# Pre-norm attention plus top-2 MoE layer as one hand-synchronised kernel

A Trainium2 kernel in raw Bass, reviewed for correctness before it was run.

## The reference

~~~python
import numpy as np
import jax
import jax.numpy as jnp
def _softmax(x, axis=-1):
    return jax.nn.softmax(x, axis=axis)
def _gelu(x):
    return jax.nn.gelu(x, approximate=True)
def _silu(x):
    return jax.nn.silu(x)
def _sigmoid(x):
    return jax.nn.sigmoid(x)
def _layernorm(x, axis=-1, eps=1e-05):
    m = jnp.mean(x, axis=axis, keepdims=True)
    v = jnp.var(x, axis=axis, keepdims=True)
    return (x - m) / jnp.sqrt(v + eps)
def _scatter_add(tgt, idx, src, axis=0):
    return tgt.at[idx].add(src)
def _segment_sum(src, seg, n):
    return jax.ops.segment_sum(src, seg, n)
kernel_name = 'mk_seq_preln_d1_jaxref_r8_dae108'
def setup_inputs(seed: int=0):
    np.random.seed(seed)
    _w = jnp.asarray
    def _L0_attn_setup():
        import jax, jax.numpy as jnp
        import numpy as np
        HIDDEN = 512
        HEADS = 32
        D_K = HIDDEN // HEADS
        key = jax.random.key(seed)
        ks = jax.random.split(key, 5)
        scale = 1.0 / np.sqrt(HIDDEN)
        x = jax.random.normal(ks[0], (2, 256, HIDDEN), dtype=jnp.float32)
        w_q = jax.random.uniform(ks[1], (HIDDEN, HIDDEN), jnp.float32, -scale, scale)
        w_k = jax.random.uniform(ks[2], (HIDDEN, HIDDEN), jnp.float32, -scale, scale)
        w_v = jax.random.uniform(ks[3], (HIDDEN, HIDDEN), jnp.float32, -scale, scale)
        w_o = jax.random.uniform(ks[4], (HIDDEN, HIDDEN), jnp.float32, -scale, scale)
        return {'x': x, 'w_q': w_q, 'w_k': w_k, 'w_v': w_v, 'w_o': w_o}
    _L0_attn_in = _L0_attn_setup()
    def _L0_ffn_setup():
        import jax, jax.numpy as jnp
        import numpy as np
        H, F, E, K = (512, 800, 8, 2)
        B, S = (1, 64)
        key = jax.random.key(seed)
        k0, k1, k2, k3, k4 = jax.random.split(key, 5)
        x = jax.random.normal(k0, (B, S, H), dtype=jnp.float32)
        gate_w = jax.random.normal(k1, (E, H), dtype=jnp.float32) * 0.02
        w1 = jax.random.normal(k2, (E, F, H), dtype=jnp.float32) * 0.02
        w3 = jax.random.normal(k3, (E, F, H), dtype=jnp.float32) * 0.02
        w2 = jax.random.normal(k4, (E, H, F), dtype=jnp.float32) * 0.02
        return {'x': x, 'gate_w': gate_w, 'w1': w1, 'w2': w2, 'w3': w3}
    _L0_ffn_in = _L0_ffn_setup()
    _d = {'L0_attn_x': _L0_attn_in['x'], 'L0_attn_w_q': _L0_attn_in['w_q'], 'L0_attn_w_k': _L0_attn_in['w_k'], 'L0_attn_w_v': _L0_attn_in['w_v'], 'L0_attn_w_o': _L0_attn_in['w_o'], 'L0_ffn_gate_w': _L0_ffn_in['gate_w'], 'L0_ffn_w1': _L0_ffn_in['w1'], 'L0_ffn_w2': _L0_ffn_in['w2'], 'L0_ffn_w3': _L0_ffn_in['w3']}
    _x0 = _d['L0_attn_x']
    _d['L0_attn_x'] = jax.random.normal(jax.random.fold_in(jax.random.key(seed), 1), (2, 512, 512), dtype=_x0.dtype)
    del _x0
    return _d
def reference(L0_attn_x, L0_attn_w_q, L0_attn_w_k, L0_attn_w_v, L0_attn_w_o, L0_ffn_gate_w, L0_ffn_w1, L0_ffn_w2, L0_ffn_w3):
    def _L0_attn_ref(x, w_q, w_k, w_v, w_o):
        import jax, jax.numpy as jnp
        import numpy as np
        HIDDEN = 512
        HEADS = 32
        D_K = HIDDEN // HEADS
        B, S, _ = x.shape
        def proj(w):
            y = jnp.einsum('bsd,ed->bse', x, w)
            return y.reshape(B, S, HEADS, D_K).transpose(0, 2, 1, 3)
        q, k, v = (proj(w_q), proj(w_k), proj(w_v))
        scores = jnp.einsum('bhqd,bhkd->bhqk', q, k) / jnp.sqrt(jnp.float32(D_K))
        attn = jax.nn.softmax(scores, axis=-1)
        out = jnp.einsum('bhqk,bhkd->bhqd', attn, v)
        out = out.transpose(0, 2, 1, 3).reshape(B, S, HIDDEN)
        return jnp.einsum('bse,oe->bso', out, w_o)
    def _L0_ffn_ref(x, gate_w, w1, w2, w3):
        import jax, jax.numpy as jnp
        import numpy as np
        H, F, E, K = (512, 800, 8, 2)
        B, S = (1, 64)
        b, s, h = x.shape
        xt = x.reshape(-1, h)
        T = xt.shape[0]
        logits = xt @ gate_w.T
        probs = jax.nn.softmax(logits, axis=-1)
        top_vals, top_idx = jax.lax.top_k(probs, K)
        top_vals = top_vals / jnp.sum(top_vals, axis=-1, keepdims=True)
        w_full = jnp.zeros((T, E), dtype=xt.dtype).at[jnp.arange(T)[:, None], top_idx].add(top_vals)
        h1 = jnp.einsum('th,efh->tef', xt, w1)
        h3 = jnp.einsum('th,efh->tef', xt, w3)
        act = jax.nn.silu(h1) * h3
        expert_out = jnp.einsum('tef,ehf->teh', act, w2)
        y = jnp.einsum('te,teh->th', w_full, expert_out)
        return y.reshape(b, s, h)
    x = L0_attn_x
    x = x + _L0_attn_ref(_layernorm(x, axis=-1), L0_attn_w_q, L0_attn_w_k, L0_attn_w_v, L0_attn_w_o)
    x = x + _L0_ffn_ref(_layernorm(x, axis=-1), L0_ffn_gate_w, L0_ffn_w1, L0_ffn_w2, L0_ffn_w3)
    return x
_drawn_inputs = setup_inputs
def setup_inputs(seed=0):
    import zlib
    import numpy as np
    out = dict(_drawn_inputs(seed))
    spreads = {}
    factors = {'L0_attn_w_q': 5.831,
     'L0_attn_w_k': 4.907,
     'L0_attn_w_v': 3.023,
     'L0_attn_w_o': 3.0,
     'L0_ffn_gate_w': 3.956,
     'L0_ffn_w1': 3.502,
     'L0_ffn_w2': 3.421,
     'L0_ffn_w3': 3.413}
    for name, (base, spread) in spreads.items():
        noise = np.random.default_rng([zlib.crc32(name.encode()), seed]).standard_normal(out[name].shape)
        drawn = base * np.exp(spread * noise) if base else spread * noise
        out[name] = jnp.asarray(drawn.astype(out[name].dtype))
    for name, factor in factors.items():
        out[name] = (out[name] * factor).astype(out[name].dtype)
    return out
~~~

## The kernel

A first version; none has passed the check yet.

The kernel computes both layernorms, 32-head attention and an 8-expert top-2 feed-forward layer in one program, with every semaphore placed by hand. Attention scores use float32r matmuls on hi/lo splits stacked along the contraction axis, with the negated row maximum as a 49th row. Ones columns beside V give the softmax sums. Tokens are ranked by matmul, scattered into 23 expert-sorted tiles, run through double-buffered expert weights in a software pipeline, gathered back and combined.

~~~python
import concourse.bass as bass
from concourse import mybir
from contextlib import ExitStack
P = 128
B, S, HID = 2, 512, 512
NH, D = 32, 16
T = B * S
NT = T // P
TPB = S // P
HC = HID // P
E, F, TOPK = 8, 800, 2
FH = F // 2
FC = -(-F // P)
FTAIL = F - (FC - 1) * P
GH = 4
NG = B * NH // GH
UNITS = 8
PROD = 3
ROWS = PROD * D
RING = 4
MT = (T * TOPK - E) // P + E
EPS = 1e-5
def moe_layer(nc: bass.Bass, x, wq, wk, wv, wo, gw, w13, w2, w2t, out):
    f32, f32r, bf16 = mybir.dt.float32, mybir.dt.float32r, mybir.dt.bfloat16
    i32, u32 = mybir.dt.int32, mybir.dt.uint32
    ALU, ACT, AX = mybir.AluOpType, mybir.ActivationFunctionType, mybir.AxisListType
    xs_dram = nc.dram_tensor("xs_sorted", [MT * P, HID], f32, kind="Internal").ap()
    ys_dram = nc.dram_tensor("ys_sorted", [MT * P, HID], f32, kind="Internal").ap()
    ctx = ExitStack()
    with ctx:
        def sem(name):
            return ctx.enter_context(nc.semaphore(name))
        def sb(c, name, shape, dt=f32):
            return c.enter_context(nc.sbuf_tensor(name, shape, dt))
        ident = sb(ctx, "ident", [P, P])
        ones_b = sb(ctx, "ones_b", [P, P], bf16)
        before_b = sb(ctx, "before_b", [P, P], bf16)
        stats = sb(ctx, "stats", [P, NT, 6])
        aggr = sb(ctx, "aggr", [P, NT, 2])
        rstd = sb(ctx, "rstd", [P, NT])
        neg_max = sb(ctx, "neg_max", [P, 2, 4 * GH])
        max_rows = sb(ctx, "max_rows", [4 * GH, 2, P], f32r)
        q_hi = sb(ctx, "q_hi", [P, NT, S], f32r)
        q_lo = sb(ctx, "q_lo", [P, NT, S], f32r)
        k_hi = sb(ctx, "k_hi", [P, NT, S], f32r)
        k_lo = sb(ctx, "k_lo", [P, NT, S], f32r)
        o_all = q_hi[:, :, :].bitcast(f32)
        wo_sb = q_lo[:, 0:HC, :].bitcast(f32)
        gathered = [t[:, :, :].bitcast(f32) for t in (k_hi, k_lo)]
        att = ExitStack()
        qs = [sb(att, f"q_stack{r}", [P, 2, S], f32r) for r in range(RING)]
        ks = [sb(att, f"k_stack{r}", [P, 2, S], f32r) for r in range(RING)]
        v_ones = sb(att, "v_ones", [P, NT, NH, 2 * D])
        o_norm = sb(att, "o_norm", [P, 2, S])
        sums = sb(att, "sums", [P, S])
        pro = ExitStack()
        wq_sb = sb(pro, "wq_sb", [P, HC, HID])
        wk_sb = sb(pro, "wk_sb", [P, HC, HID])
        wv_sb = sb(pro, "wv_sb", [P, HC, HID])
        x_sb = sb(pro, "x_sb", [P, NT, HID])
        xn_sb = sb(pro, "xn_sb", [P, TPB, HID])
        xnT = sb(pro, "xnT", [P, HC, T])
        pro.close()
        probs_t = sb(att, "probs_t", [P, 2, GH, TPB, S])
        att.close()
        x1 = sb(ctx, "x1", [P, NT, HID])
        xn2 = sb(ctx, "xn2", [P, NT, HID])
        xn2T = sb(ctx, "xn2T", [P, 2, HC, P])
        gw_sb = sb(ctx, "gw_sb", [P, HC, E])
        w13_sb = [sb(ctx, f"w13_sb{r}", [P, HC, 2 * F]) for r in range(2)]
        w2_sb = [sb(ctx, f"w2_sb{r}", [P, FC, HID]) for r in range(2)]
        xg = sb(ctx, "xg", [P, 2, HID])
        xgT = sb(ctx, "xgT", [P, HC, P])
        gate = sb(ctx, "gate", [P, F])
        act = sb(ctx, "act", [P, F])
        actT = sb(ctx, "actT", [P, FC, P])
        y_sb = sb(ctx, "y_sb", [P, 2, HID])
        e_of = sb(ctx, "e_of", [P, NT, E])
        e_before = sb(ctx, "e_before", [P, E, E])
        tile_of = sb(ctx, "tile_of", [P, MT, E])
        lmax = sb(ctx, "lmax", [P, NT])
        lsh = sb(ctx, "lsh", [P, NT, E])
        pe_ = sb(ctx, "pe_", [P, NT, E])
        psums = sb(ctx, "psums", [P, NT])
        prec = sb(ctx, "prec", [P, NT])
        pr = sb(ctx, "pr", [P, NT, E])
        top = sb(ctx, "top", [P, NT, E])
        top_i = sb(ctx, "top_i", [P, NT, E], u32)
        top_f = sb(ctx, "top_f", [P, NT, E])
        wsum = sb(ctx, "wsum", [P, NT])
        wrec = sb(ctx, "wrec", [P, NT])
        wtok = sb(ctx, "wtok", [P, TOPK, NT])
        pick = sb(ctx, "pick", [P, TOPK, NT, E])
        picks = sb(ctx, "picks", [P, NT, E], bf16)
        n_i = sb(ctx, "n_i", [P, E], i32)
        c_i = sb(ctx, "c_i", [P, E], i32)
        c_f = sb(ctx, "c_f", [P, E])
        c_bef = sb(ctx, "c_bef", [P, E, E])
        first = sb(ctx, "first", [P, E])
        ends = sb(ctx, "ends", [P, E])
        slot_e = sb(ctx, "slot_e", [P, NT, E])
        slot_p = sb(ctx, "slot_p", [P, TOPK, NT, E])
        slot_f = sb(ctx, "slot_f", [P, TOPK, NT])
        slot_i = sb(ctx, "slot_i", [P, TOPK, NT], u32)
        passed = sb(ctx, "passed", [P, MT, E])
        tile_f = sb(ctx, "tile_f", [P, MT])
        tile_i = sb(ctx, "tile_i", [P, MT], i32)
        ps4 = ctx.enter_context(nc.psum_tensor("ps4", [P, 4, 512], f32))
        ps2 = ctx.enter_context(nc.psum_tensor("ps2", [P, 2, 512], f32))
        ps_o = ctx.enter_context(nc.psum_tensor("ps_o", [P, 512], f32))
        ps_m = ctx.enter_context(nc.psum_tensor("ps_m", [P, 512], f32))
        banks = [ps4[:, i, :] for i in range(4)] + [ps2[:, i, :] for i in range(2)] + [ps_o[:, :], ps_m[:, :]]
        NB = len(banks)
        s_x = [sem(f"s_x{b}") for b in range(B)]
        s_wq, s_wk, s_wv, s_wo, s_gw = (sem(n) for n in ("s_wq", "s_wk", "s_wv", "s_wo", "s_gw"))
        s_const = sem("s_const")
        s_dve = sem("s_dve")
        s_var, s_std = sem("s_var"), sem("s_std")
        s_xn = sem("s_xn")
        s_job = sem("s_job")
        s_ja = sem("s_ja")
        s_jd = sem("s_jd")
        s_stack = [sem(f"s_stack{r}") for r in range(RING)]
        s_row = [sem(f"s_row{r}") for r in range(RING)]
        s_sn = sem("s_sn")
        s_mx = sem("s_mx")
        s_mt = sem("s_mt")
        s_mr = sem("s_mr")
        s_st = sem("s_st")
        s_ex = sem("s_ex")
        s_pv = sem("s_pv")
        s_on = sem("s_on")
        s_oc = [sem(f"s_oc{r}") for r in range(2)]
        s_zero = sem("s_zero")
        s_zt = sem("s_zt")
        s_zs = sem("s_zs")
        s_op, s_res, s_xn2, s_t2, s_t2e, s_lg = (sem(n) for n in ("s_op", "s_res", "s_xn2", "s_t2", "s_t2e", "s_lg"))
        s_lsh, s_lex, s_pick, s_rank, s_slot = (sem(n) for n in ("s_lsh", "s_lex", "s_pick", "s_rank", "s_slot"))
        s_scat = sem("s_scat")
        s_w13 = [sem(f"s_w13_{r}") for r in range(2)]
        s_w2 = [sem(f"s_w2_{r}") for r in range(2)]
        s_xg = [sem(f"s_xg{r}") for r in range(2)]
        s_l1, s_l2, s_xt, s_at = (sem(n) for n in ("s_l1", "s_l2", "s_xt", "s_at"))
        s_xe, s_ae, s_ad, s_silu, s_act, s_ye = (sem(n) for n in ("s_xe", "s_ae", "s_ad", "s_silu", "s_act", "s_ye"))
        s_ys = [sem(f"s_ys{r}") for r in range(2)]
        s_g = [sem(f"s_g{n}") for n in range(2)]
        s_half, s_fin, s_out = sem("s_half"), sem("s_fin"), sem("s_out")
        jobs = []
        for b in range(B):
            jobs += [("t", b, i) for i in range(TPB)]
            jobs += [(kind, b, i) for kind in "qk" for i in range(HC)]
            jobs += [("v", b, i) for i in range(TPB)]
        n_of = {j: n for n, j in enumerate(jobs)}
        a_count = [n + 1 for n in range(len(jobs))]
        d_count, c = [], 0
        for j in jobs:
            c += j[0] in "qk"
            d_count.append(c)
        def job_read(eng, n):
            if jobs[n][0] in "qk":
                eng.wait_ge(s_jd, d_count[n])
            eng.wait_ge(s_ja, a_count[n])
        def head_at(g, j):
            return 64 * (j % 2), j // 2
        def scores_at(u2):
            j, qt = divmod(u2, TPB)
            return j, qt, (j % 2) * 8 + (j // 2) * TPB + qt
        block = ctx.enter_context(nc.Block())
        @block.sync
        def _(sp):
            x_t = x.rearrange("(n p) h -> p n h", p=P)
            sp.dma_start(x_sb[:, 0:TPB, :], x_t[:, 0:TPB, :]).then_inc(s_x[0], 16)
            sp.dma_start(wq_sb[:, :, :], wq.rearrange("p (c e) -> p c e", c=HC)).then_inc(s_wq, 16)
            sp.dma_start(wk_sb[:, :, :], wk.rearrange("p (c e) -> p c e", c=HC)).then_inc(s_wk, 16)
            sp.dma_start(x_sb[:, TPB:NT, :], x_t[:, TPB:NT, :]).then_inc(s_x[1], 16)
            sp.dma_start(wv_sb[:, :, :], wv.rearrange("p (c e) -> p c e", c=HC)).then_inc(s_wv, 16)
            sp.wait_ge(s_const, 5)
            for s in range(-3, NG + 1):
                g = s + 3
                if g < NG:
                    b, r = g // 8, g % RING
                    if s >= 1:
                        sp.wait_ge(s_st, UNITS * s)
                    h0, slot = 64 * (g % 2), g // 2
                    last = jobs[n_of[("k", b, (g // 2) % HC)]]
                    sp.wait_ge(s_jd, d_count[n_of[last]])
                    for par in range(2):
                        for part, (qsrc, ksrc) in enumerate(((q_hi, k_hi), (q_lo, k_hi), (q_hi, k_lo))):
                            for p in range(2):
                                lo = h0 + 32 * par + D * p
                                dst = slice(64 * par + D * part, 64 * par + D * (part + 1))
                                sp.dma_start(qs[r][dst, p, :].bitcast(f32), qsrc[lo:lo + D, slot, :].bitcast(f32)).then_inc(s_stack[r], 16)
                                sp.dma_start(ks[r][dst, p, :].bitcast(f32), ksrc[lo:lo + D, slot, :].bitcast(f32)).then_inc(s_stack[r], 16)
                g = s + 2
                if 0 <= g < NG:
                    r = g % RING
                    sp.wait_ge(s_mr, g + 1)
                    for par in range(2):
                        row = 64 * par + ROWS
                        sp.dma_start(qs[r][row:row + 1, :, :].bitcast(f32).rearrange("a p (t c) -> a (p t) c", c=P),
                                     max_rows[8 * par:8 * par + 8, g % 2, :].bitcast(f32)).then_inc(s_row[r], 16)
                g = s - 1
                if g >= 0:
                    sp.wait_ge(s_on, g + 1)
                    for j in range(GH):
                        lo = 64 * (g % 2) + D * j
                        sp.dma_start(o_all[lo:lo + D, g // 2, :],
                                     o_norm[32 * j:32 * j + D, g % 2, :]).then_inc(s_oc[g % 2], 16)
                if g == 8:
                    sp.dma_start(wo_sb, wo.rearrange("p (c e) -> p c e", c=HC)).then_inc(s_wo, 16)
            sp.wait_ge(s_pv, NG)
            sp.wait_ge(s_on, NG)
            sp.dma_start(x1[:, :, :], x_t).then_inc(s_x[0], 16)
            sp.dma_start(gw_sb[:, :, :], gw.rearrange("p (c e) -> p c e", c=HC)).then_inc(s_gw, 16)
            sp.wait_ge(s_slot, 1)
            def loads(i, r):
                e = sp.value_load(tile_i[0:1, bass.ds(i, 1)], min_val=0, max_val=E - 1)
                sp.dma_start(xg[:, r, :], xs_dram[bass.ds(i * P, P), :]).then_inc(s_xg[r], 16)
                sp.dma_start(w13_sb[r][:, :, :].rearrange("p c f -> p (c f)"),
                             w13[bass.ds(e, 1), :, :].rearrange("a p n -> (a p) n")).then_inc(s_w13[r], 16)
                return e
            def loads2(e, r):
                sp.dma_start(w2_sb[r][:, 0:FC - 1, :].rearrange("p c f -> p (c f)"),
                             w2[bass.ds(e, 1), :, :].rearrange("a p n -> (a p) n")).then_inc(s_w2[r], 16)
                sp.dma_start(w2_sb[r][0:FTAIL, FC - 1, :],
                             w2t[bass.ds(e, 1), :, :].rearrange("a p n -> (a p) n")).then_inc(s_w2[r], 16)
            def store(i, r):
                sp.wait_ge(s_ye, i + 1)
                sp.dma_start(ys_dram[bass.ds(i * P, P), :], y_sb[:, r, :]).then_inc(s_ys[r], 16)
            sp.wait_ge(s_scat, 16 * NT * TOPK)
            for i in range(2):
                loads2(loads(i, i), i)
            def step(i, r):
                sp.wait_ge(s_l1, i + 1)
                e = loads(i + 2, r)
                sp.wait_ge(s_l2, i + 1)
                loads2(e, r)
                store(i, r)
            with sp.Fori(0, (MT - 3) // 2) as m:
                step(2 * m, 0)
                step(2 * m + 1, 1)
            i = MT - 3
            step(i, i % 2)
            for i in (MT - 2, MT - 1):
                store(i, i % 2)
            for t in range(NT):
                sp.wait_ge(s_fin, t + 1)
                sp.dma_start(out[t * P:(t + 1) * P, :], x1[:, t, :]).then_inc(s_out, 16)
            sp.wait_ge(s_out, 16 * NT)
        @block.gpsimd
        def _(pool):
            pool.memset(ident[:, :], 0.0).then_inc(s_zero, 1)
            pool.memset(before_b[:, :], 1.0).then_inc(s_zero, 1)
            pool.wait_ge(s_zero, 2)
            pool.affine_select(out=ident[:, :], in_=ident[:, :], compare_op=ALU.not_equal, fill=1.0,
                               base=0, pattern=[[-1, P]], channel_multiplier=1).then_inc(s_const, 1)
            pool.affine_select(out=before_b[:, :], in_=before_b[:, :], compare_op=ALU.is_gt, fill=0.0,
                               base=0, pattern=[[1, P]], channel_multiplier=-1).then_inc(s_const, 1)
            pool.memset(ones_b[:, :], 1.0).then_inc(s_const, 1)
            pool.memset(v_ones[:, :, :, D:2 * D], 1.0).then_inc(s_const, 1)
            for r in range(RING):
                last = pool.memset(ks[r][:, :, :].bitcast(f32), 1.0)
            last.then_inc(s_const, 1)
            pool.wait_ge(s_pv, NG)
            pool.wait_ge(s_on, NG)
            pool.memset(w13_sb[0][:, :, :], 0.0).then_inc(s_zt, 1)
            pool.iota(e_of[:, :, :], pattern=[[0, NT], [1, E]], base=0, channel_multiplier=0,
                      allow_small_or_imprecise_dtypes=True).then_inc(s_const, 1)
            pool.iota(tile_of[:, :, :], pattern=[[1, MT], [0, E]], base=0, channel_multiplier=0,
                      allow_small_or_imprecise_dtypes=True).then_inc(s_const, 1)
            pool.memset(e_before[:, :, :], 1.0).then_inc(s_zt, 1)
            pool.wait_ge(s_zt, 2)
            pool.affine_select(out=e_before[:, :, :], in_=e_before[:, :, :], compare_op=ALU.is_gt, fill=0.0,
                               base=0, pattern=[[1, E], [-1, E]], channel_multiplier=0).then_inc(s_const, 1)
            xs_t = xs_dram.rearrange("(n p) h -> p n h", p=P)
            zeros = w13_sb[0][:, :, :].rearrange("p c f -> p (c f)")
            n0 = 0
            while n0 < MT:
                n = min(12, MT - n0)
                pool.dma_start(xs_t[:, n0:n0 + n, :],
                               zeros[:, 0:n * HID].rearrange("p (n h) -> p n h", n=n)).then_inc(s_zs, 16)
                n0 += n
            pool.wait_ge(s_zs, 16 * 2)
            pool.wait_ge(s_slot, 1)
            for t in range(NT):
                for k in range(TOPK):
                    pool.indirect_dma_start(
                        out=xs_dram[:, :], out_offset=bass.IndirectOffsetOnAxis(ap=slot_i[:, k, t:t + 1], axis=0),
                        in_=xn2[:, t, :], in_offset=None).then_inc(s_scat, 16)
            for r in range(2):
                pool.wait_ge(s_ys[r], 16 * ((MT + 1 - r) // 2))
            for t in range(NT):
                for k in range(TOPK):
                    pool.indirect_dma_start(
                        out=gathered[k][:, t, :], out_offset=None, in_=ys_dram[:, :],
                        in_offset=bass.IndirectOffsetOnAxis(ap=slot_i[:, k, t:t + 1], axis=0)).then_inc(s_g[k], 16)
        @block.tensor
        def _(pe):
            pe.wait_ge(s_const, 5)
            for n, (kind, b, i) in enumerate(jobs):
                if n >= NB:
                    job_read(pe, n - NB)
                o = banks[n % NB]
                if kind == "t":
                    pe.wait_ge(s_xn, b * TPB + i + 1)
                    for c in range(HC):
                        last = pe.transpose(o[:, c * P:(c + 1) * P], xn_sb[:, i, c * P:(c + 1) * P], ident[:, :])
                elif kind in "qk":
                    w = wq_sb if kind == "q" else wk_sb
                    pe.wait_ge(s_wq if kind == "q" else s_wk, 16)
                    pe.wait_ge(s_ja, a_count[n_of[("t", b, TPB - 1)]])
                    for c in range(HC):
                        last = pe.matmul(o, w[:, c, i * P:(i + 1) * P], xnT[:, c, b * S:(b + 1) * S],
                                         start=(c == 0), stop=(c == HC - 1))
                else:
                    pe.wait_ge(s_wv, 16)
                    t0 = b * S + i * P
                    for c in range(HC):
                        last = pe.matmul(o, xnT[:, c, t0:t0 + P], wv_sb[:, c, :],
                                         start=(c == 0), stop=(c == HC - 1))
                last.then_inc(s_job, 1)
            for n in range(len(jobs) - NB, len(jobs)):
                job_read(pe, n)
            def pv(g, half):
                if half == 0 and g >= 1:
                    pe.wait_ge(s_on, g)
                for kc in (2 * half, 2 * half + 1):
                    for j in range(GH):
                        last = pe.matmul(ps_o[32 * j:32 * j + 32, :],
                                         v_ones[:, (g // 8) * TPB + kc, (g % 8) * GH + j, :],
                                         probs_t[:, g % 2, j, kc, :], start=(kc == 0), stop=(kc == TPB - 1),
                                         tile_position=(0, 32 * j))
                if half:
                    last.then_inc(s_pv, 1)
            for s in range(-2, NG + 1):
                ga = s + 2
                if ga < NG:
                    pe.wait_ge(s_stack[ga % RING], 16 * 24 * (ga // RING + 1))
                if 0 <= s < NG:
                    pe.wait_ge(s_row[s % RING], 32 * (s // RING + 1))
                if s >= 1:
                    pe.wait_ge(s_ex, UNITS * s)
                for u in range(UNITS):
                    if 0 <= s < NG:
                        n = s * UNITS + u
                        if n >= 2:
                            pe.wait_ge(s_ex, n - 1)
                        j, kc2 = divmod(u, 2)
                        base, p = head_at(s, j)
                        for c in range(2):
                            kc = 2 * kc2 + c
                            last = pe.matmul(ps4[:, 2 * (n % 2) + c, :],
                                             ks[s % RING][base:base + ROWS + 1, p, kc * P:(kc + 1) * P],
                                             qs[s % RING][base:base + ROWS + 1, p, :], start=True, stop=True)
                        last.then_inc(s_st, 1)
                    if ga < NG:
                        for c in range(2):
                            j, qt, _ = scores_at(2 * u + c)
                            n = ga * 16 + 2 * u + c
                            base, p = head_at(ga, j)
                            if n >= 2:
                                pe.wait_ge(s_mx, n - 1)
                            pe.matmul(ps2[:, n % 2, :], qs[ga % RING][base:base + ROWS, p, qt * P:(qt + 1) * P],
                                      ks[ga % RING][base:base + ROWS, p, :], start=True, stop=True).then_inc(s_sn, 1)
                    if s >= 1 and u in (3, 7):
                        pv(s - 1, u // 4)
                if ga < NG:
                    pe.wait_ge(s_mx, 16 * (ga + 1))
                    if ga >= 1:
                        pe.wait_ge(s_mr, ga)
                    pe.transpose(ps_m[0:4 * GH, 0:P], neg_max[:, ga % 2, :], ident[:, :]).then_inc(s_mt, 1)
            pe.wait_ge(s_wo, 16)
            for r in range(2):
                pe.wait_ge(s_oc[r], 16 * GH * NG // 2)
            for t in range(NT):
                if t >= 4:
                    pe.wait_ge(s_res, t - 3)
                b, qt = divmod(t, TPB)
                for c in range(HC):
                    last = pe.matmul(ps4[:, t % 4, :], o_all[:, b * HC + c, qt * P:(qt + 1) * P], wo_sb[:, c, :],
                                     start=(c == 0), stop=(c == HC - 1))
                last.then_inc(s_op, 1)
            pe.wait_ge(s_gw, 16)
            for t in range(NT):
                pe.wait_ge(s_xn2, t + 1)
                if t >= 2:
                    pe.wait_ge(s_t2e, t - 1)
                for c in range(HC):
                    last = pe.transpose(ps2[:, t % 2, c * P:(c + 1) * P], xn2[:, t, c * P:(c + 1) * P], ident[:, :])
                last.then_inc(s_t2, 1)
                pe.wait_ge(s_t2e, t + 1)
                for c in range(HC):
                    last = pe.matmul(ps_o[:, t * E:(t + 1) * E], xn2T[:, t % 2, c, :], gw_sb[:, c, :],
                                     start=(c == 0), stop=(c == HC - 1))
                last.then_inc(s_lg, 1)
            pe.wait_ge(s_pick, 1)
            pk = picks[:, :, :].rearrange("p t e -> p (t e)")
            for d in range(1, NT):
                pe.matmul(ps_m[:, d * E:NT * E], ones_b[:, :], pk[:, 0:(NT - d) * E],
                          start=(d == 1), stop=False, skip_group_check=True)
            pe.matmul(ps_m[:, 0:NT * E], before_b[:, :], pk, start=False, stop=True, skip_group_check=True)
            for t in range(NT):
                last = pe.matmul(ps2[:, 0, 0:E], ones_b[:, :], pk[:, t * E:(t + 1) * E],
                                 start=(t == 0), stop=(t == NT - 1))
            last.then_inc(s_rank, 1)
            def rows_in(i, r, n):
                pe.wait_ge(s_xg[r], 16 * n)
                if not (isinstance(i, int) and i == 0):
                    pe.wait_ge(s_xe, i)
                for c in range(HC):
                    last = pe.transpose(ps_m[:, c * P:(c + 1) * P], xg[:, r, c * P:(c + 1) * P], ident[:, :])
                last.then_inc(s_xt, 1)
            def up(i, r, n):
                pe.wait_ge(s_w13[r], 16 * n)
                pe.wait_ge(s_xe, i + 1)
                if not (isinstance(i, int) and i == 0):
                    pe.wait_ge(s_act, i)
                for q in range(4):
                    for c in range(HC):
                        last = pe.matmul(ps4[:, q, 0:FH], xgT[:, c, :], w13_sb[r][:, c, q * FH:(q + 1) * FH],
                                         start=(c == 0), stop=(c == HC - 1))
                return last
            def down(i, r, n):
                pe.wait_ge(s_w2[r], 32 * n)
                pe.wait_ge(s_ae, 2 * (i + 1))
                pe.wait_ge(s_ad, i + 1)
                if not (isinstance(i, int) and i == 0):
                    pe.wait_ge(s_ye, i)
                for c in range(FC):
                    k = P if c < FC - 1 else FTAIL
                    last = pe.matmul(ps_o[:, :], actT[0:k, c, :], w2_sb[r][0:k, c, :],
                                     start=(c == 0), stop=(c == FC - 1))
                last.then_inc(s_l2, 1)
            def inner_t(i):
                pe.wait_ge(s_act, i + 1)
                for c in range(FC):
                    k = P if c < FC - 1 else FTAIL
                    last = pe.transpose(ps2[0:k, c // 4, (c % 4) * P:(c % 4 + 1) * P],
                                        act[:, c * P:c * P + k], ident[:, :])
                last.then_inc(s_at, 1)
            def step(i, r, n, first=False, more=True):
                up(i, r, n).then_inc(s_l1, 1)
                if more:
                    rows_in(i + 1, 1 - r, n + r)
                if not first:
                    down(i - 1, 1 - r, n - 1 + r)
                inner_t(i)
            rows_in(0, 0, 1)
            step(0, 0, 1, first=True)
            with pe.Fori(0, (MT - 3) // 2) as m:
                step(2 * m + 1, 1, m + 1)
                step(2 * m + 2, 0, m + 2)
            step(MT - 2, (MT - 2) % 2, (MT - 2) // 2 + 1)
            step(MT - 1, (MT - 1) % 2, (MT - 1) // 2 + 1, more=False)
            down(MT - 1, (MT - 1) % 2, (MT - 1) // 2 + 1)
        @block.scalar
        def _(a):
            def root(n, t0):
                a.wait_ge(s_var, n)
                a.activation(rstd[:, t0:t0 + TPB], rstd[:, t0:t0 + TPB], ACT.Sqrt).then_inc(s_std, 1)
            for b in range(B):
                root(b + 1, b * TPB)
            for n, (kind, b, i) in enumerate(jobs):
                o = banks[n % NB]
                a.wait_ge(s_job, n + 1)
                if kind == "t":
                    t0 = b * S + i * P
                    a.activation(xnT[:, :, t0:t0 + P], o.rearrange("p (c t) -> p c t", c=HC), ACT.Copy).then_inc(s_ja, 1)
                elif kind == "v":
                    a.activation(v_ones[:, b * TPB + i, :, 0:D], o.rearrange("p (h d) -> p h d", d=D),
                                 ACT.Copy).then_inc(s_ja, 1)
                else:
                    hi = q_hi if kind == "q" else k_hi
                    a.activation(hi[:, b * HC + i, :], o, ACT.Copy).then_inc(s_ja, 1)
            for s in range(-2, NG + 1):
                if 0 <= s < NG:
                    if s >= 2:
                        a.wait_ge(s_pv, s - 1)
                    for u in range(UNITS):
                        n = s * UNITS + u
                        a.wait_ge(s_st, n + 1)
                        j, kc2 = divmod(u, 2)
                        a.activation(probs_t[:, s % 2, j, 2 * kc2:2 * kc2 + 2, :],
                                     ps4[:, 2 * (n % 2):2 * (n % 2) + 2, :], ACT.Exp, scale=D ** -0.5).then_inc(s_ex, 1)
                ga = s + 2
                if ga < NG:
                    a.wait_ge(s_mt, ga + 1)
                    if ga >= 2:
                        a.wait_ge(s_row[(ga - 2) % RING], 32 * ((ga - 2) // RING + 1))
                    a.activation(max_rows[:, ga % 2, :], ps_m[0:4 * GH, 0:P], ACT.Copy).then_inc(s_mr, 1)
            for t in range(NT):
                if t % TPB == 0:
                    root(B + t // TPB + 1, t)
                a.wait_ge(s_t2, t + 1)
                if t >= 2:
                    a.wait_ge(s_lg, t - 1)
                a.activation(xn2T[:, t % 2, :, :], ps2[:, t % 2, :].rearrange("p (c t) -> p c t", c=HC),
                             ACT.Copy).then_inc(s_t2e, 1)
            a.wait_ge(s_lsh, 1)
            a.activation(pe_[:, :, :], lsh[:, :, :], ACT.Exp).then_inc(s_lex, 1)
            def silu(i):
                a.wait_ge(s_l1, i + 1)
                if not (isinstance(i, int) and i == 0):
                    a.wait_ge(s_act, i)
                a.activation(gate[:, :].rearrange("p (h f) -> p h f", h=2), ps4[:, 0:2, 0:FH],
                             ACT.Silu).then_inc(s_silu, 1)
            def y_out(i, r, turn):
                a.wait_ge(s_l2, i + 1)
                if turn is not None:
                    a.wait_ge(s_ys[r], 16 * turn)
                a.activation(y_sb[:, r, :], ps_o[:, :], ACT.Copy).then_inc(s_ye, 1)
            def inner_out(i):
                a.wait_ge(s_at, i + 1)
                a.activation(actT[:, 0:4, :], ps2[:, 0, :].rearrange("p (c t) -> p c t", c=4), ACT.Copy).then_inc(s_ae, 1)
                a.activation(actT[0:FTAIL, FC - 1, :], ps2[0:FTAIL, 1, 2 * P:3 * P], ACT.Copy).then_inc(s_ae, 1)
            silu(0)
            inner_out(0)
            silu(1)
            y_out(0, 0, None)
            inner_out(1)
            silu(2)
            y_out(1, 1, None)
            inner_out(2)
            with a.Fori(0, (MT - 3) // 2) as m:
                silu(2 * m + 3)
                y_out(2 * m + 2, 0, m + 1)
                inner_out(2 * m + 3)
                silu(2 * m + 4)
                y_out(2 * m + 3, 1, m + 1)
                inner_out(2 * m + 4)
            y_out(MT - 1, 0, (MT - 1) // 2)
        @block.vector
        def _(v):
            chain, norms = [0], [0]
            def link(ins):
                chain[0] += 1
                ins.then_inc(s_dve, 1)
                v.wait_ge(s_dve, chain[0])
            def norm(src, dst, t0, n, done, free):
                for t in range(t0, t0 + n):
                    ins = v.bn_stats(stats[:, t, :], src[:, t, :])
                link(ins)
                for t in range(t0, t0 + n):
                    ins = v.bn_aggr(aggr[:, t, :], stats[:, t, :])
                link(ins)
                v.tensor_scalar(rstd[:, t0:t0 + n], aggr[:, t0:t0 + n, 1], EPS, None, ALU.add).then_inc(s_var, 1)
                norms[0] += 1
                v.wait_ge(s_std, norms[0])
                link(v.reciprocal(rstd[:, t0:t0 + n], rstd[:, t0:t0 + n]))
                if free is not None:
                    v.wait_ge(s_job, free)
                for k in range(n):
                    t = t0 + k
                    v.tensor_scalar(dst(t), src[:, t, :], aggr[:, t, 0:1], rstd[:, t:t + 1],
                                    ALU.subtract, ALU.mult).then_inc(done, 1)
            for b in range(B):
                v.wait_ge(s_x[b], 16)
                norm(x_sb, lambda t: xn_sb[:, t % TPB, :], b * TPB, TPB, s_xn, n_of[("t", 0, TPB - 1)] + 1 if b else None)
            for n, (kind, b, i) in enumerate(jobs):
                if kind in "qk":
                    hi, lo = (q_hi, q_lo) if kind == "q" else (k_hi, k_lo)
                    v.wait_ge(s_ja, a_count[n])
                    v.tensor_tensor(lo[:, b * HC + i, :], banks[n % NB], hi[:, b * HC + i, :].bitcast(f32),
                                    ALU.subtract).then_inc(s_jd, 1)
            for s in range(-2, NG + 1):
                ga = s + 2
                if ga < NG:
                    if ga >= 2:
                        v.wait_ge(s_mt, ga - 1)
                    for u2 in range(16):
                        _, _, col = scores_at(u2)
                        n = ga * 16 + u2
                        v.wait_ge(s_sn, n + 1)
                        v.tensor_reduce(neg_max[:, ga % 2, col:col + 1], ps2[:, n % 2, :], AX.X, ALU.max,
                                        negate=True).then_inc(s_mx, 1)
                g = s - 1
                if g >= 0:
                    v.wait_ge(s_pv, g + 1)
                    if g >= 2:
                        v.wait_ge(s_oc[g % 2], 16 * GH * (g // 2))
                    link(v.stream_shuffle(sums[:, :], ps_o[:, :], [D] * 32))
                    link(v.reciprocal(sums[:, :], sums[:, :]))
                    v.tensor_tensor(o_norm[:, g % 2, :], ps_o[:, :], sums[:, :], ALU.mult).then_inc(s_on, 1)
            v.wait_ge(s_x[0], 32)
            for t in range(NT):
                v.wait_ge(s_op, t + 1)
                ins = v.tensor_tensor(x1[:, t, :], ps4[:, t % 4, :], x1[:, t, :], ALU.add).then_inc(s_res, 1)
                if t % TPB == TPB - 1:
                    v.wait_ge(s_res, t + 1)
                    norm(x1, lambda t: xn2[:, t, :], t + 1 - TPB, TPB, s_xn2, None)
            v.wait_ge(s_lg, NT)
            v.wait_ge(s_const, 8)
            lg = ps_o[:, 0:NT * E].rearrange("p (t e) -> p t e", e=E)
            wide = lambda a: a.unsqueeze(2).broadcast_to([P, NT, E])
            link(v.tensor_reduce(lmax[:, :], lg, AX.X, ALU.max))
            v.tensor_tensor(lsh[:, :, :], lg, wide(lmax[:, :]), ALU.subtract).then_inc(s_lsh, 1)
            v.wait_ge(s_lex, 1)
            link(v.tensor_reduce(psums[:, :], pe_[:, :, :], AX.X, ALU.add))
            link(v.reciprocal(prec[:, :], psums[:, :]))
            link(v.tensor_tensor(pr[:, :, :], pe_[:, :, :], wide(prec[:, :]), ALU.mult))
            for t in range(NT):
                ins = v.max(top[:, t, :], pr[:, t, :])
            link(ins)
            for t in range(NT):
                ins = v.max_index(top_i[:, t, :], top[:, t, :], pr[:, t, :])
            link(ins)
            v.tensor_reduce(wsum[:, :], top[:, :, 0:TOPK], AX.X, ALU.add)
            link(v.tensor_copy(top_f[:, :, :], top_i[:, :, :]))
            v.reciprocal(wrec[:, :], wsum[:, :])
            for k in range(TOPK):
                ins = v.tensor_tensor(pick[:, k, :, :], e_of[:, :, :], wide(top_f[:, :, k]), ALU.is_equal)
            link(ins)
            v.tensor_tensor(picks[:, :, :], pick[:, 0, :, :], pick[:, 1, :, :], ALU.add).then_inc(s_pick, 1)
            for k in range(TOPK):
                v.tensor_tensor(wtok[:, k, :], top[:, :, k], wrec[:, :], ALU.mult)
            v.wait_ge(s_rank, 1)
            link(v.tensor_scalar(n_i[:, :], ps2[:, 0, 0:E], float(P - 1), None, ALU.add))
            link(v.tensor_scalar(c_i[:, :], n_i[:, :], 7, None, ALU.arith_shift_right))
            link(v.tensor_copy(c_f[:, :], c_i[:, :]))
            link(v.tensor_tensor(c_bef[:, :, :], e_before[:, :, :],
                                 c_f[:, :].unsqueeze(1).broadcast_to([P, E, E]), ALU.mult))
            link(v.tensor_reduce(first[:, :], c_bef[:, :, :], AX.X, ALU.add))
            v.scalar_tensor_tensor(slot_e[:, :, :], first[:, :].unsqueeze(1).broadcast_to([P, NT, E]), float(P),
                                   ps_m[:, 0:NT * E].rearrange("p (t e) -> p t e", e=E), ALU.mult, ALU.add)
            link(v.tensor_tensor(ends[:, :], first[:, :], c_f[:, :], ALU.add))
            for k in range(TOPK):
                v.tensor_tensor(slot_p[:, k, :, :], pick[:, k, :, :], slot_e[:, :, :], ALU.mult)
            link(v.tensor_tensor(passed[:, :, :], ends[:, :].unsqueeze(1).broadcast_to([P, MT, E]),
                                 tile_of[:, :, :], ALU.is_le))
            v.tensor_reduce(slot_f[:, :, :], slot_p[:, :, :, :], AX.X, ALU.add)
            link(v.tensor_reduce(tile_f[:, :], passed[:, :, :], AX.X, ALU.add))
            v.tensor_copy(slot_i[:, :, :], slot_f[:, :, :])
            v.tensor_scalar(tile_i[:, :], tile_f[:, :], float(E - 1), None, ALU.min).then_inc(s_slot, 1)
            def rows_t(i):
                v.wait_ge(s_xt, i + 1)
                v.tensor_copy(xgT[:, :, :].rearrange("p c t -> p (c t)"), ps_m[:, :]).then_inc(s_xe, 1)
            def gated(i):
                v.wait_ge(s_silu, i + 1)
                if not (isinstance(i, int) and i == 0):
                    v.wait_ge(s_at, i)
                v.tensor_tensor(act[:, :].rearrange("p (h f) -> p h f", h=2), gate[:, :].rearrange("p (h f) -> p h f", h=2),
                                ps4[:, 2:4, 0:FH], ALU.mult).then_inc(s_act, 1)
            def inner_out(i):
                v.wait_ge(s_at, i + 1)
                v.tensor_copy(actT[:, 4:6, :].rearrange("p c t -> p (c t)"), ps2[:, 1, 0:2 * P]).then_inc(s_ad, 1)
            rows_t(0)
            gated(0)
            rows_t(1)
            inner_out(0)
            with v.Fori(1, MT - 1) as i:
                gated(i)
                rows_t(i + 1)
                inner_out(i)
            gated(MT - 1)
            inner_out(MT - 1)
            v.wait_ge(s_g[0], 16 * NT)
            v.wait_ge(s_g[1], 16 * NT)
            for t in range(NT):
                v.scalar_tensor_tensor(x1[:, t, :], gathered[0][:, t, :], wtok[:, 0, t:t + 1], x1[:, t, :],
                                       ALU.mult, ALU.add).then_inc(s_half, 1)
                v.wait_ge(s_half, t + 1)
                v.scalar_tensor_tensor(x1[:, t, :], gathered[1][:, t, :], wtok[:, 1, t:t + 1], x1[:, t, :],
                                       ALU.mult, ALU.add).then_inc(s_fin, 1)
def kernel(L0_attn_x, L0_attn_w_q, L0_attn_w_k, L0_attn_w_v, L0_attn_w_o,
           L0_ffn_gate_w, L0_ffn_w1, L0_ffn_w2, L0_ffn_w3):
    import numpy as np
    import concourse.bacc as bacc
    from concourse.bass_utils import run_bass_kernel_spmd
    def rows_first(w_t):
        r, n = w_t.shape
        return np.ascontiguousarray(w_t.reshape(r // P, P, n).transpose(1, 0, 2).reshape(P, -1))
    order = np.array([(4 * g + 2 * p + par) * D + d
                      for g in range(NH // GH) for par in range(2) for p in range(2) for d in range(D)])
    w1, w2, w3 = (np.asarray(w) for w in (L0_ffn_w1, L0_ffn_w2, L0_ffn_w3))
    w13 = np.concatenate([w1, w3], axis=1).transpose(0, 2, 1)
    w13 = np.ascontiguousarray(w13.reshape(E, HC, P, 2 * F).transpose(0, 2, 1, 3).reshape(E, P, -1))
    w2_t = w2.transpose(0, 2, 1)
    main = (FC - 1) * P
    w2_main = np.ascontiguousarray(
        w2_t[:, :main, :].reshape(E, FC - 1, P, HID).transpose(0, 2, 1, 3).reshape(E, P, -1))
    arrays = {
        "x": np.asarray(L0_attn_x).reshape(T, HID),
        "wq": rows_first(np.asarray(L0_attn_w_q).T[:, order]),
        "wk": rows_first(np.asarray(L0_attn_w_k).T[:, order]),
        "wv": rows_first(np.asarray(L0_attn_w_v).T),
        "wo": rows_first(np.asarray(L0_attn_w_o).T),
        "gw": rows_first(np.asarray(L0_ffn_gate_w).T),
        "w13": w13,
        "w2": w2_main,
        "w2t": np.ascontiguousarray(w2_t[:, main:, :]),
    }
    nc = bacc.Bacc("TRN2", target_bir_lowering=False, num_devices=1)
    args = [nc.dram_tensor(k, a.shape, mybir.dt.from_np(a.dtype), kind="ExternalInput").ap() for k, a in arrays.items()]
    args.append(nc.dram_tensor("out", (T, HID), mybir.dt.float32, kind="ExternalOutput").ap())
    moe_layer(nc, *args)
    r = run_bass_kernel_spmd(nc, [arrays], core_ids=[0])
    return r.results[0]["out"].reshape(B, S, HID)
~~~

## The check

The check is the build for the chip, then a run in the instruction-level simulator with its race detector on. The run must end, and the outputs must be finite and agree with the reference within bounds. The ways it can end:

A. it passes
B. a data race: two accesses to the same memory (SBUF, PSUM or DRAM) that nothing orders, a PSUM bank conflict among them
C. a semaphore race: a wait that different increments can meet, or an increment or clear that is not ordered with a wait and can change what the wait sees
D. deadlock or hang: instructions wait on each other for ever, whether the build finds the cycle, the simulator stops, or the run times out
E. NaN or inf turns up in an output or on the way
F. wrong values: finite, but they differ from the reference by more than the check allows
G. a read of memory that was never written or still holds another tile's data, or an access out of bounds
H. the build refuses the kernel: no space, an operand or instruction that the hardware rules do not allow, or a check of the builder such as low-precision accumulation
I. the chip stops the program with an error

## The review, before the run

**Space.** The persistent tensors take 68,000 bytes per partition. Attention adds 71,680 + 65,536, about 205 KB in all. The MoE set adds about 142,976, about 211 KB in all. Both are under about 208 KiB, though the second is tight.

**Overlays.** `probs_t` replaces the prologue tensors. ACT first writes it after `s_st`, which PE raises after every job matmul. `x1`, `xn2` and `w13_sb` replace `qs`, `ks`, `v_ones` and `o_norm`. They follow `s_pv`/`s_on` at NG, or `s_slot` and `s_scat`, which come after PE's wait on `s_oc`. `wo_sb` lands on `q_lo` slots 0–3 after `s_on` reaches 9, when the stack DMAs for groups 0–7 are done. Safe.

**Prologue.** There are 32 jobs over 8 banks. `job_read` waits for ACT, and for DVE on q/k jobs. DVE reads a bank only after `s_ja`, so the two readers are ordered. Safe.

**Attention counts.** Each group issues 24 stack DMAs, and PE waits for `16 * 24 * (ga // RING + 1)`. There are two row DMAs, waited as 32. The ring is refilled after `UNITS * s` score units. `ps4`, `ps2`, `ps_m` and `ps_o` are each released by `s_ex`, `s_mx`, `s_mr` and `s_on`. Stepping sp, PE, ACT and DVE from s = -3 to 16 finds no cycle. The four PV groups open in `ps_o` sit in different 32-partition quadrants.

**Layout.** `order` maps (par, p) to head 4g+2p+par = 4g+j, which matches `v_ones` and `o_all`. The ks row 48 keeps its memset 1.0, and the qs row 48 is written by DMA before it is read.

**Routing.** The first rank matmul has start set and clears the bank's written bits, so columns 0–7 are overwritten by the `before_b` matmul. MT = 15 + 8 = 23 covers the worst split. Unused rows are zeroed before the scatter. The 16 scatters in flight write disjoint rows, which needs a detector that resolves indices.

**MoE trips.** Fori runs 10 times on sp, PE and ACT. sp steps 0–20 load tiles 2–22. PE covers 1–20 in the loop and 21–22 after it. The counts `n + r` and `n - 1 + r` match each buffer's turn. ACT turns reach 11 for the last even tile, and the pool waits are 12 and 11 stores. `xgT`, `act`, `actT`, `gate` and `y_sb` are all released before reuse.

**Least trusted: evacuation of `ps2` bank 1 after `inner_t`.** Chunks 4, 5 and 6 all land in `ps2[:, 1, :]`. ACT's `inner_out` waits for `s_at >= i+1`, copies bank 0, then reads `ps2[0:FTAIL, 1, 2 * P:3 * P]`. DVE's `inner_out` waits for the same `s_at` value and reads `ps2[:, 1, 0:2 * P]`. Both touch bank 1 on partitions 0–31.

ACT raises `s_ae` and DVE raises `s_ad`, but only PE waits on them, in `down`. Neither reader waits for the other, in any of the 23 tiles. The columns differ and both accesses are reads, so no value is at stake in an ordinary race sense. The Trainium skill (PSUM — Partial Sum Buffer) counts two engines in one bank and quadrant as a collision, disjoint columns and read against read included.

In time, ACT's 512-column bank 0 copy probably outlasts DVE's 256-column read. That is timing, not order. Everywhere else the kernel gives ACT and DVE separate banks or a semaphore. The forecast depends on whether the detector applies the bank rule to two reads; if it asks for a write, this place passes.

**Smaller doubts.** The row DMA pairs a `[1, 8, 128]` destination with an `[8, 128]` source. The float32r operands arrive through float32-bitcast DMAs. Both are build questions.

**Numerics.** The hi/lo products restore score precision. Rounding of the maximum is a per-query shift that cancels. The other matmuls are fp32, apart from the bf16 counting of 0/1 picks.

Chances: A 0.38, B 0.43, C 0.01, D 0.02, E 0.01, F 0.04, G 0.02, H 0.08, I 0.01.

Forecast: B

## The result

The version failed with a data race.

~~~text
PsumBankConflict: PSUM bank conflict (core 0): Activation READ(ps2) and the earlier DVE READ(ps2) both use PSUM bank 5, partitions 0-31, and nothing orders them: the earlier instruction is DVE instruction #431 and engine Activation is only synchronized with DVE instructions through #429. Two engines may not access one 2048-byte PSUM bank within the same 32-partition quadrant at the same time, reads included and whether or not their bytes overlap (here partitions 0-127 on DVE and 0-31 on Activation): the bank is one single-ported RAM per partition and the hardware does not arbitrate. On trn2 the NEFF runs to completion and NRT reports TRAINIUM_NC_ERROR_TYPE_PSUM_COLLISION (NRT_EXEC_COMPLETED_WITH_ERR, code 1004), a colliding read can return corrupted data and a colliding Activation or DVE write is mostly dropped; measured for every pairing of a PE write, an Activation read or write and a DVE read or write in one block, clean across quadrants and across banks. Order the two with a semaphore wait, or put them on different banks. (neuron-cc's scheduler fences such pairs, in a pass concourse does not run; Tile serializes the accesses to each PSUM bank.)
Prior Instruction I-4119 : DVE TensorCopy wait:S[s_at]>=1 out=[dt.float32@actT_set+512:[[896, 128], [1, 256]]] in=[dt.float32@ps2_set+512:[[1024, 128], [1, 256]]]  update:S[s_ad]++1
Current Instruction I-3228 : ACT Activation out=[dt.float32@actT_set+768:[[896, 32], [1, 128]]] in=[dt.float32@ps2_set+768:[[1024, 32], [1, 128]], 0, 1, 0] func=ActivationFunctionType.Copy  update:S[s_ae]++1
~~~

## The repair

A later version passed the same check. Against the failing version:

~~~diff
--- before.py
+++ after.py
@@ -422,7 +422,7 @@
                 return last
             def down(i, r, n):
                 pe.wait_ge(s_w2[r], 32 * n)
-                pe.wait_ge(s_ae, 2 * (i + 1))
+                pe.wait_ge(s_ae, i + 1)
                 pe.wait_ge(s_ad, i + 1)
                 if not (isinstance(i, int) and i == 0):
                     pe.wait_ge(s_ye, i)
@@ -512,7 +512,6 @@
             def inner_out(i):
                 a.wait_ge(s_at, i + 1)
                 a.activation(actT[:, 0:4, :], ps2[:, 0, :].rearrange("p (c t) -> p c t", c=4), ACT.Copy).then_inc(s_ae, 1)
-                a.activation(actT[0:FTAIL, FC - 1, :], ps2[0:FTAIL, 1, 2 * P:3 * P], ACT.Copy).then_inc(s_ae, 1)
             silu(0)
             inner_out(0)
             silu(1)
@@ -642,7 +641,8 @@
                                 ps4[:, 2:4, 0:FH], ALU.mult).then_inc(s_act, 1)
             def inner_out(i):
                 v.wait_ge(s_at, i + 1)
-                v.tensor_copy(actT[:, 4:6, :].rearrange("p c t -> p (c t)"), ps2[:, 1, 0:2 * P]).then_inc(s_ad, 1)
+                v.tensor_copy(actT[:, 4:6, :].rearrange("p c t -> p (c t)"), ps2[:, 1, 0:2 * P])
+                v.tensor_copy(actT[0:FTAIL, FC - 1, :], ps2[0:FTAIL, 1, 2 * P:3 * P]).then_inc(s_ad, 1)
             rows_t(0)
             gated(0)
             rows_t(1)
~~~

## Which parts matter

Each of these was run through the same check:

- only the part of the repair at lines 425 to 425 (from `pe.wait_ge(s_ae, 2 * (i + 1))`) of the failing version: failed with a data race, as before
- only the part of the repair at lines 515 to 515 (from `a.activation(actT[0:FTAIL, FC - 1, :], ps2[0:FTAIL, 1, 2 * P:3 * P], A`) of the failing version: deadlocked ("DeadlockException: Deadlock detected! / simulate(): machine quiescent with 8 timeline(s) still parked — deadlock: /   core 0 I-2651: parked on SemWait { wait: SyncWait { sync_type: semaphore, id: 159, ant_name: Some("s_ae"), wait_mode: sem_ge_reg, wait_value: None, wait_reg: Some("PE_tmp_2647") }, receive_overhead_ns: 12 }")
- only the part of the repair at lines 645 to 645 (from `v.tensor_copy(actT[:, 4:6, :].rearrange("p c t -> p (c t)"), ps2[:, 1,`) of the failing version: failed with a data race, as before
- the repair without its part at lines 425 to 425 (from `pe.wait_ge(s_ae, 2 * (i + 1))`) of the failing version: deadlocked ("DeadlockException: Deadlock detected! / simulate(): machine quiescent with 9 timeline(s) still parked — deadlock: /   core 0 I-2651: parked on SemWait { wait: SyncWait { sync_type: semaphore, id: 159, ant_name: Some("s_ae"), wait_mode: sem_ge_reg, wait_value: None, wait_reg: Some("PE_tmp_2647") }, receive_overhead_ns: 12 }")
- the repair without its part at lines 515 to 515 (from `a.activation(actT[0:FTAIL, FC - 1, :], ps2[0:FTAIL, 1, 2 * P:3 * P], A`) of the failing version: failed with a data race, as before
- the repair without its part at lines 645 to 645 (from `v.tensor_copy(actT[:, 4:6, :].rearrange("p c t -> p (c t)"), ps2[:, 1,`) of the failing version: read memory that it had not written, or went out of bounds ("RuntimeError: Attempt to read data for sbuf tensor actT (id: 48) accessed memory that's potentially conflicting with /   - probs_t (line 34, ")

## Why

`inner_t` transposes the seven chunks of `act` (six of 128 columns, the last of `FTAIL`) into `ps2[0:k, c // 4, (c % 4) * P:(c % 4 + 1) * P]`. Chunks 0 to 3 fill `ps2[:, 0, :]` and chunks 4, 5 and 6 share `ps2[:, 1, :]`. `ps4` holds banks 0 to 3, so `ps2[:, 1, :]` is PSUM bank 5. The tail has `FTAIL` = 800 - 6·128 = 32 rows, which are partitions 0-31.

Two engines empty that one bank. DVE copies chunks 4 and 5 from `ps2[:, 1, 0:2 * P]` and raises `s_ad`. ACT copies bank 4, then reads the tail from `ps2[0:FTAIL, 1, 2 * P:3 * P]` and raises `s_ae`. Both `inner_out` functions open with a wait for `s_at` at `i + 1`. A single PE increment releases both, and neither waits for the other. Only PE waits on `s_ad` and `s_ae`, in `down`.

The message fits tile 0. The only DVE copy of this shape that waits for `s_at` at 1 is DVE's `inner_out(0)`. Before it, DVE issues `gated(0)` and then `rows_t(1)`. PE's `inner_t(0)` waits for `s_act`, so through `s_at` ACT knows that `gated(0)` is done. That agrees with "only synchronized with DVE instructions through #429" against #431, if `gated(0)`, `rows_t(1)` and `inner_out(0)` are #429 to #431. By tile 1, ACT's `silu(1)` would also have covered `rows_t(1)`. The columns are disjoint and both accesses are reads, but the rule goes by bank and quadrant.

The repair has three parts, and the part runs show that all three are needed.

- Line 515 removes ACT's read of bank 5, and with it the conflict. Every run that keeps that line still failed with the race.
- Line 645 moves the tail copy to DVE, whose queue already reads the bank, and puts `s_ad` on the later copy. Without it nobody writes `actT[0:FTAIL, FC - 1, :]`. The run then stopped on a read of `actT` bytes that conflict with `probs_t`.
- Line 425 matches PE's wait to the new count. ACT now raises `s_ae` once per tile, so the wait becomes `i + 1`. With the old `2 * (i + 1)` and line 515 removed, both runs deadlocked.

The deadlock can be counted at the first loop trip. In `step(1, ...)` PE runs `up(1)`, `rows_in(2)`, then `down(0)`, which waits for `s_ae` to reach 2. ACT's code order is `inner_out(0)`, `silu(1)`, `y_out(0)`, `inner_out(1)`. After `inner_out(0)` the count is 1, and the next increment lies in `inner_out(1)`, behind `y_out(0)`. `y_out(0)` waits for `s_l2`, which PE raises only at the end of `down(0)`.

This is a cure, not a silencing. After it only PE and DVE touch bank 5 in this phase. PE's next write, `inner_t(i + 1)`, waits for `s_act` from `gated(i + 1)`, which DVE issues after both copies. Making ACT wait for `s_ad` at `i + 1` before its tail read would also order the pair (not run).

The evidence does not settle whether the two reads would have overlapped in time, or what the repair costs in speed.

## On a chip

It can do harm on a chip: the Trainium skill (PSUM — Partial Sum Buffer) records that simultaneous ACT and DVE reads of one bank and quadrant raise `PSUM_COLLISION`, end the run with status 1004 and mostly return wrong data, disjoint columns included. The tool message says the same, except that a colliding read "can return corrupted data". Harm needs the two reads to coincide, and nothing shown times them.

## The review in hindsight

The review forecast B and named the exact pair of lines, the bank and the partitions. The deciding step was to follow `s_ae` and `s_ad` to their only waiter: "Neither reader waits for the other, in any of the 23 tiles."

Two points were weak. It left the forecast to "whether the detector applies the bank rule to two reads", although it had cited the skill page that counts read against read as a collision, and the check lists PSUM bank conflicts under B. Its "no value is at stake in an ordinary race sense" is right as qualified, but it did not add that, by the same page, colliding readers mostly get wrong data.

Its timing remark, that ACT's bank 0 copy "probably outlasts DVE's 256-column read", also left out that `rows_t(i + 1)` stands before `inner_out(i)` in DVE's queue, in every tile but the last. DVE's read may therefore start later than `s_at`. The review rightly gave that remark no weight as an ordering.

## What to carry to other kernels

When ACT and DVE share the work of emptying PSUM, list the engines per bank and quadrant rather than per column range, and count reads as conflicts. One producer semaphore that releases two readers orders neither against the other, and a third engine waiting for both does not help. When a copy moves from one engine to another, move its semaphore count too: here dropping one increment without changing the `2 * (i + 1)` wait deadlocked, and dropping the copy without replacing it left its output unwritten.
